# A change to a kernel

A Trainium2 kernel in raw Bass. Each change is traced through the code before it is run; then its result is given, and at the end why.

## The inputs

From the reference program:

~~~python
kernel_name = 'mk_gnn_ffn_d4_gnn_r8_fc1d30'
~~~

The reference program's inputs, by name, type and shape:

~~~text
x: float32 [512, 512]
src: int32 [8704]
dst: int32 [8704]
edge_attr_2: float32 [8704, 2]
edge_weight: float32 [8704]
L0_gnn_Wq: float32 [512, 512]
L0_gnn_bq: float32 [512]
L0_gnn_Wk: float32 [512, 512]
L0_gnn_bk: float32 [512]
L0_gnn_Wv: float32 [512, 512]
L0_gnn_bv: float32 [512]
L0_gnn_Wo: float32 [512, 512]
L0_gnn_bo: float32 [512]
L0_ffn_ln1_g: float32 [512]
L0_ffn_ln1_b: float32 [512]
L0_ffn_Wq: float32 [512, 512]
L0_ffn_bq: float32 [512]
L0_ffn_Wk: float32 [512, 512]
L0_ffn_bk: float32 [512]
L0_ffn_Wv: float32 [512, 512]
L0_ffn_bv: float32 [512]
L0_ffn_Wo: float32 [512, 512]
L0_ffn_bo: float32 [512]
L0_ffn_gate_W: float32 [512, 8]
L0_ffn_gate_b: float32 [8]
L0_ffn_W1: float32 [8, 512, 2048]
L0_ffn_b1: float32 [8, 2048]
L0_ffn_W2: float32 [8, 2048, 512]
L0_ffn_b2: float32 [8, 512]
L1_gnn_Wl: float32 [3, 512, 512]
L1_gnn_bl: float32 [3, 512]
L1_gnn_Wr: float32 [3, 512, 512]
L1_gnn_br: float32 [3, 512]
L1_gnn_We: float32 [3, 2, 512]
L1_gnn_att: float32 [3, 512]
L1_gnn_b_out: float32 [3, 512]
L1_gnn_gamma: float32 [3, 512]
L1_gnn_beta: float32 [3, 512]
L1_ffn_ln_g: float32 [512]
L1_ffn_ln_b: float32 [512]
L1_ffn_attn_w: float32 [512, 512]
L1_ffn_attn_b: float32 [512]
L1_ffn_gate_w: float32 [8, 512]
L1_ffn_fc1_w: float32 [8, 2048, 512]
L1_ffn_fc1_b: float32 [8, 2048]
L1_ffn_fc2_w: float32 [8, 512, 2048]
L1_ffn_fc2_b: float32 [8, 512]
L1_ffn_next_w: float32 [512, 512]
L1_ffn_next_b: float32 [512]
L2_gnn_weight: float32 [512, 512]
L2_gnn_bias: float32 [512]
L2_ffn_gate_w: float32 [512, 16]
L2_ffn_w1: float32 [16, 512, 256]
L2_ffn_b1: float32 [16, 256]
L2_ffn_w2: float32 [16, 256, 512]
L2_ffn_b2: float32 [16, 512]
L2_ffn_sw1: float32 [512, 256]
L2_ffn_sb1: float32 [256]
L2_ffn_sw2: float32 [256, 512]
L2_ffn_sb2: float32 [512]
L3_gnn_gate_W: float32 [512, 4]
L3_gnn_gate_b: float32 [4]
L3_gnn_Wl: float32 [4, 2, 512, 512]
L3_gnn_bl: float32 [4, 2, 512]
L3_gnn_Wr: float32 [4, 2, 512, 512]
L3_ffn_router_w: float32 [8, 512]
L3_ffn_w_gate: float32 [8, 512, 1024]
L3_ffn_w_up: float32 [8, 512, 1024]
L3_ffn_w_down: float32 [8, 1024, 512]
~~~

## The kernel

This version passes the check below. Parts that the changes do not touch are left out, as marked.

~~~python
from contextlib import ExitStack
import concourse.bass as bass
import numpy as np
from concourse import mybir
F32 = mybir.dt.float32
F16 = mybir.dt.float16
BF16 = mybir.dt.bfloat16
I32 = mybir.dt.int32
U32 = mybir.dt.uint32
F32R = mybir.dt.float32r
ALU = mybir.AluOpType
ACT = mybir.ActivationFunctionType
AX = mybir.AxisListType
P = 128
N = 512
D = 512
T = N // P
EDGES = 8704
ET = EDGES // P
EB = ET + T
EA = EB + T
# ... lines 22 to 24 left out
EXPERTS = 8
NEG = -1e30
EPS = 1e-5
FAR = 2.0 ** 50
# ... lines 29 to 36 left out
class Ticker:
    def __init__(self, sem):
        self.sem, self.base = sem, 0
    def at(self, n):
        return self.base + n
# ... lines 42 to 47 left out
    def link(self, ins):
        self.n += 1
        ins.then_inc(self.t.sem, 1)
        self.eng.wait_ge(self.t.sem, self.t.at(self.n) + self.loop)
# ... lines 52 to 57 left out
def bcast(v, n=P):
    return v.rearrange("(a d) -> a d", a=1).to_broadcast([n, v.shape[0]])
def sb(c, k, name, shape, dt=F32, side=None):
    k.uid += 1
    return c.enter_context(k.nc.sbuf_tensor(f"{name}_{k.uid}", shape, dt, side=side))
# ... lines 63 to 71 left out
    for ticker, n in pairs:
# ... lines 73 to 129 left out
        ch = Chain(v, k.dve_step)
# ... lines 131 to 210 left out
def split3(v, ch, parts, value, rest):
    ch.link(v.tensor_copy(parts[0], value))
    ch.link(v.tensor_tensor(rest, value, parts[0], ALU.subtract))
    ch.link(v.tensor_copy(parts[1], rest))
    ch.link(v.tensor_tensor(rest, rest, parts[1], ALU.subtract))
    return v.tensor_copy(parts[2], rest)
# ... lines 217 to 220 left out
class Adjacency:
# ... lines 222 to 229 left out
    def run(self, edges, early):
        k = self.k
        with ExitStack() as c:
            parts = sb(c, k, "parts", [P, ET, 7], BF16)
            rest = sb(c, k, "rest", [P, ET, 2])
            oh_s, oh_d = [[sb(c, k, n, [P, N], BF16) for _ in range(self.AHEAD)] for n in ("oh_s", "oh_d")]
            stats, mv = sb(c, k, "stats", [P, T, 6]), sb(c, k, "mv", [P, T, 2])
# ... lines 237 to 361 left out
def layernorm(k, x, rows, cols, gain=None, relu=False, early=None, gain_loaded=None):
    nc = k.nc
    with ExitStack() as c:
        stats = sb(c, k, "stats", [P, T, 6])
# ... lines 366 to 420 left out
    def __init__(self, k, c, x, rows, cols, gain=None, gain_loaded=None):
        self.k, self.x, self.rows, self.cols, self.gain, self.gain_loaded = k, x, rows, cols, gain, gain_loaded
        self.stats, self.root, self.normed, self.turned, self.cols_v, self.cols_a = signals(
            c, k, "norm_stats", "norm_root", "normed_rows", "norm_turned", "norm_cols_v", "norm_cols_a")
        self.st, self.mv, self.rstd = sb(c, k, "stats", [P, T, 6]), sb(c, k, "mv", [P, T, 2]), sb(c, k, "rstd", [P, T])
    def vector(self, v):
        k, x, rows, mv, rstd, gain = self.k, self.x, self.rows, self.mv, self.rstd, self.gain
        ch = Chain(v, k.dve_step)
# ... lines 429 to 473 left out
def mm_rows(pe, k, bank, cols, w, start=True, stop=True):
# ... lines 475 to 479 left out
def mm_cols(pe, k, bank, w, cols, start=True, stop=True):
# ... lines 481 to 485 left out
def attention(k, w, mask, base, out, more=None, counts=None, edges=None):
# ... lines 487 to 489 left out
    with ExitStack() as c:
        W = [sb(c, k, f"w{j}", [P, T, D]) for j in range(4)]
# ... lines 492 to 494 left out
        E = sb(c, k, "e", [P, 4, 2, N])
# ... lines 496 to 680 left out
class Routing:
    def __init__(self, k, c, cols, gate, bias, width, how, choices):
        self.k, self.cols, self.gate, self.bias, self.width, self.how = k, cols, gate, bias, width, how
# ... lines 684 to 690 left out
        self.at = sb(c, k, "at", [P, T, 8], U32)
# ... lines 692 to 698 left out
    def tensor(self, pe, bank=0):
        k, width = self.k, self.width
        pe.wait_ge(k.gate_loaded.sem, k.gate_loaded.at(32 if self.bias is not None else 16))
# ... lines 702 to 711 left out
        lg, mx, sm, top, at, atf, masks, wt = (self.lg, self.mx, self.sm, self.top, self.at, self.atf, self.masks,
                                               self.wt)
        ch = Chain(v, k.dve_step)
# ... lines 715 to 753 left out
    def scalar(self, a, bank=0):
        k = self.k
        a.wait_ge(k.gate_mm.sem, k.gate_mm.at(1))
        a.activation(self.logits_at[0:self.width, :], k.ps[0:self.width, bank, :], ACT.Copy).then_inc(k.gate_rows.sem, 1)
# ... lines 758 to 765 left out
class RoutedFfn:
    def __init__(self, k, c, r, norm, granules, w, hidden, gated, spread, result, beside=None, spare=None, y=None):
# ... lines 768 to 771 left out
        self.kept = [Ticker(k.c.enter_context(k.nc.semaphore(f"ffn_kept{granules}_{u}"))) for u in range(2)]
# ... lines 773 to 816 left out
    def first_weights(self, sp, g, e):
# ... lines 818 to 821 left out
        for at, ticker in ((0, k.ffn_first[u]), (half, k.ffn_second[u])):
            for q, m in enumerate((w["Wg"], w["Wu"]) if self.gated else (w["W1"],)):
                sp.dma_start(self.W1[u][q][:, :, at:at + half], m[bass.ds(e, 1)].rearrange(
                    "a (k p) n -> p (a k) n", p=P)[:, :, at:at + half]).then_inc(ticker.sem, 16)
# ... lines 826 to 959 left out
    def scalar(self, a):
# ... lines 961 to 964 left out
        def step(g):
# ... lines 966 to 968 left out
            for q in range(quads):
                a.wait_ge(k.ffn_mm.sem, k.ffn_mm.at(quads * g + q + 1))
                if self.gated:
# ... lines 972 to 974 left out
                    if q == quads - 1:
# ... lines 976 to 978 left out
                        a.activation(self.y[u], k.ps[:, 5 + u, :], ACT.Copy).then_inc(k.ffn_y.sem, 1)
# ... lines 980 to 1002 left out
        ch = Chain(v, k.dve_step)
# ... lines 1004 to 1009 left out
        n_e, before = k.ps[:, 2, 0:EXPERTS], k.ones[:, 0:EXPERTS]
# ... lines 1011 to 1032 left out
        ch = Chain(v, k.dve_step)
# ... lines 1034 to 1102 left out
        ch = Chain(v, k.dve_step)
# ... lines 1104 to 1123 left out
    def pool(self, gp):
# ... lines 1125 to 1136 left out
        first = EXPERTS - 1
# ... lines 1138 to 1145 left out
        if self.beside is not None:
            for q in range(self.quads):
                gp.wait_ge(k.ffn_hidden.sem, k.ffn_hidden.at(self.quads * first + q + 1))
# ... lines 1149 to 1151 left out
        last = gp.value_load(self.own_i[0:1, G + 1:G + 2], min_val=first, max_val=G - 1)
# ... lines 1153 to 1155 left out
        self.further(gp, last, first, G - 1, keep, after)
# ... lines 1157 to 1162 left out
    def run(self):
# ... lines 1164 to 1184 left out
        done(*[(t[u], n * halves[u]) for t, n in zip((k.ffn_first, k.ffn_second, k.ffn_third),
                                                      self.counts()) for u in range(2)],
             (self.first_places, 1), *[(x, 1) for x in (self.last_placed, self.last_turned, self.last_cols)],
             (self.last_added, T), (self.summed, 0 if self.out is None else T),
             (k.stored[0], 0 if self.out is None else 16 * T), (k.ffn_tok[0], 16 * (halves[0] - 1)), (k.ffn_tok[1], 16 * halves[1]),
             *[(k.ffn_back[q][t], 16) for q in range(choices) for t in range(T)],
             (k.emptied, 16 * (G - 1)), (k.chosen, 1), (k.ranks, 1), (k.placed_tokens, 1), (k.owned, 1),
             (k.ffn_sent, 16 * T * choices), (k.ffn_turned, G), (k.ffn_cols, G), (k.ffn_mm, quads * G),
             (k.ffn_hidden, quads * G), (k.ffn_out, G), (k.ffn_y, G), (k.ffn_act, quads * G if self.gated else 0))
class Gat:
# ... lines 1195 to 1214 stand in the diff
             "tile_cols", "aggregated")
        self.oht, self.pen = [sb(c, k, n, [P, EA * P], BF16) for n in ("oht", "pen")]
        spare = ahead.spare
        self.eaT = spare[:, 4096:4096 + self.QUADS * P // 2].bitcast(BF16)
        self.we = spare[:, 5312:5312 + 3 * D // 2].bitcast(BF16).rearrange("p (l n) -> p l n", l=3)
        self.pick = sb(c, k, "pick", [P, EA, T])
        self.dst_far = sb(c, k, "dst_far", [P, EA])
# ... lines 1222 to 1228 left out
        self.eac, self.L, self.sdot, self.me = [sb(c, k, n, [P, EA]) for n in ("eac", "L", "sdot", "me")]
# ... lines 1230 to 1234 left out
        room = ahead.room
# ... lines 1236 to 1238 left out
        self.r = [room[:, 4096 + u * D:4096 + (u + 1) * D] for u in range(QUAD)]
        weights = [room[:, 0:3072]] * 2 + [self.oht[:, 0:6144].bitcast(F32)]
        self.os, self.dh, self.dl = [[[w[:, b + u * n // 2:b + (u + 1) * n // 2].bitcast(F16) for u in range(DEEP)]
                                      for w in weights] for b, n in ((0, N), (DEEP * N // 2, P), (DEEP * (N + P) // 2, P))]
        tiles = [room[:, 5120:7168]] * 2 + [self.pen[:, 0:2 * T * N].bitcast(F32)]
        self.A = [[w[:, t * N:(t + 1) * N] for t in range(T)] for w in tiles]
# ... lines 1245 to 1252 stand in the diff
        self.own_f = room[:, 9472:9472 + EA]
        self.w_in, self.w_rest, self.w_br = room[0:72, 9664:9728], room[0:72, 9728:9792], room[0:24, 9888:9952]
        self.w3 = [room[0:72, 9792 + 32 * q:9824 + 32 * q].bitcast(BF16) for q in range(3)]
    def at(self, words, i, width):
        if i < T:
            return width * i
        x, s = words[i // WORD], 2 * (i % WORD) - {P: 0, D: 2}[width]
        return (x >> s if s > 0 else x << -s if s < 0 else x) & (width * (T - 1))
    def words(self, eng, first=0, last=EW):
        return [eng.value_load(self.k.words[0:1, w:w + 1], min_val=0, max_val=P * T ** WORD - 1)
                for w in range(first, last)]
    def layer_in(self, sp, l):
        k = self.k
        for j, m in enumerate(("L1_gnn_Wl", "L1_gnn_Wr")):
            if l:
                done_with = (self.xl_done, self.xr_done)[j]
# ... lines 1269 to 1272 left out
        for dst, m in ((self.bl, k.i["L1_gnn_bl"][l]),
                       (self.b_out, k.i["L1_gnn_b_out"][l]), (self.web[:, 0, :], k.i["L1_gnn_We"][l, 0]),
                       (self.web[:, 1, :], k.i["L1_gnn_We"][l, 1])):
            sp.dma_start(dst, bcast(m)).then_inc(self.vectors.sem, 16)
    def gains_in(self, sp, l):
        k = self.k
        for j, m in enumerate(("L1_gnn_gamma", "L1_gnn_beta")):
            sp.dma_start(self.gain[:, j, :], bcast(k.i[m][l])).then_inc(self.gain_rows.sem, 16)
            if l < self.LAYERS - 1:
                sp.dma_start(self.gain_c[:, j, :], k.i[("gat_gc", "gat_bc")[j]][l]).then_inc(self.gain_cols.sem, 16)
    def sync(self, sp):
        k = self.k
        for to, m in ((self.w_in[0:24, :], "L1_gnn_bl"), (self.w_br, "L1_gnn_br")):
            sp.dma_start(to, k.i[m].rearrange("l (a n) -> (l a) n", n=64)).then_inc(self.we_in.sem, 16)
        sp.dma_start(self.w_in[24:72, :], k.i["L1_gnn_We"].rearrange("l c (a n) -> (l c a) n", n=64)
# ... lines 1288 to 1293 stand in the diff
        sp.wait_ge(self.we_stored.sem, self.we_stored.at(48))
        for g in range(4):
            for j, q in enumerate((0, 1, 0, 2, 0, 1)):
                sp.dma_start(self.we[32 * g + 2 * j:32 * g + 2 * j + 2, :, :],
                             k.we_d[q, 3 * D:9 * D].rearrange("(l c n) -> c l n", l=3, c=2)
                             ).then_inc(self.we_loaded.sem, 16)
            sp.dma_start(self.we[32 * g + 12:32 * g + 15, :, :], k.we_d[:, 0:3 * D].rearrange("q (l n) -> q l n", l=3)
                         ).then_inc(self.we_loaded.sem, 16)
        for l in range(self.LAYERS):
            for t in range(T):
                sp.wait_ge(self.rows_ready.sem, self.rows_ready.at(T * l + t + 1))
                sp.dma_start(k.xl_d[t * P:(t + 1) * P, :], self.XL[:, t, :]).then_inc(self.rows_stored.sem, 16)
# ... lines 1306 to 1311 left out
            if l < self.LAYERS - 1:
                sp.dma_start(self.att, bcast(k.i["L1_gnn_att"][l + 1])).then_inc(self.vectors.sem, 16)
        sp.wait_ge(self.product.sem, self.product.at(EA * self.LAYERS))
        sp.wait_ge(self.linear.sem, self.linear.at(self.QUADS * self.LAYERS))
        self.ahead.first(sp)
    def pool(self, gp):
        k = self.k
        gp.memset(self.eap[:, :, 15:32], 0.0)
        gp.memset(self.eap[:, :, 12:15], 1.0).then_inc(k.pool_step.sem, 1)
        for l in range(self.LAYERS):
# ... lines 1322 to 1327 stand in the diff
                gp.indirect_dma_start(self.G[:, u, :], None, k.xl_d,
                                      bass.IndirectOffsetOnAxis(ap=k.src_i[:, i:i + 1].bitcast(U32), axis=0)
                                      ).then_inc(k.pool_slot[u].sem, 16)
    def landed(self, eng, l, i):
# ... lines 1332 to 1337 left out
    def tensor(self, pe):
        k = self.k
        pe.wait_ge(self.dst_out.sem, self.dst_out.at(1))
        pe.transpose(k.psb[0:EA, 7, 0:P], self.dstb, k.identb[:]).then_inc(self.dst_turned.sem, 1)
# ... lines 1342 to 1349 left out
    def turn_rows(self, pe, l, t):
        k = self.k
        pe.wait_ge(self.normed.sem, self.normed.at(T * l + t + 1))
        if l:
            pe.wait_ge(self.tile_cols.sem, self.tile_cols.at(T * l))
        for f in range(T):
# ... lines 1356 to 1385 stand in the diff
        pe.wait_ge(self.matrix[0].sem, self.matrix[0].at(16 * (l + 1)))
        for t in range(T):
            for f in range(T):
                if t == 0:
                    pe.wait_ge(self.cols.sem, self.cols.at(T * l + f + 1))
# ... lines 1391 to 1404 stand in the diff
                              start=(f == 0), stop=(f == T - 1))
            m.then_inc(self.xr_done.sem, 1)
    def edge_products(self, pe, l):
        k = self.k
        words = self.words(pe)
        pe.wait_ge(self.rows_ready.sem, self.rows_ready.at(T * (l + 1)))
        if l == 0:
            pe.wait_ge(self.we_loaded.sem, self.we_loaded.at(16 * 28))
        for two in range(0, EA, 2):
            for i in (two, two + 1):
# ... lines 1415 to 1422 left out
                pe.matmul(k.ps[:, (i + T) % DEEP, :], self.eaT[32 * g:32 * g + 15, q * P:(q + 1) * P],
# ... lines 1424 to 1492 left out
    def scalar(self, a):
# ... lines 1494 to 1496 left out
        a.wait_ge(self.dst_turned.sem, self.dst_turned.at(1))
        a.activation(self.dstT[0:EA, :], k.psb[0:EA, 7, 0:P], ACT.Copy).then_inc(self.dst_rows.sem, 1)
        for l in range(self.LAYERS):
            if l:
                a.wait_ge(self.gain_cols.sem, self.gain_cols.at(32 * l))
            for f in range(T):
                a.wait_ge(self.turned.sem, self.turned.at(T * l + f + 1))
                if l:
                    m = a.activation(k.NT[:, f, :], k.ps[:, f, :], ACT.Relu, scale=self.gain_c[:, 0, f:f + 1],
                                     bias=self.gain_c[:, 1, f:f + 1])
                else:
                    m = a.activation(k.NT[:, f, :], k.ps[:, f, :], ACT.Copy)
                m.then_inc(self.cols.sem, 1)
            for t in range(T):
# ... lines 1511 to 1527 stand in the diff
            for i in range(EA):
                if i >= DEEP:
                    a.wait_ge(self.added.sem, self.added.at(EA * l + i - DEEP + 1))
                a.activation(self.dh[l][i % DEEP], self.pen[:, i * P:(i + 1) * P], ACT.Relu, scale=-1.0,
                             bias=self.L[:, i:i + 1]).then_inc(self.high.sem, 1)
            a.wait_ge(self.added.sem, self.added.at(EA * (l + 1)))
            for t in range(T):
                a.activation(self.A[l][t], k.ps[:, T + t, :], ACT.Copy, accum_out=self.den[:, t:t + 1]
                             ).then_inc(self.tile_out.sem, 1)
            for t in range(T):
                self.roots(a, l + 1, t)
    def roots(self, a, n, t):
# ... lines 1540 to 1562 stand in the diff
        for t in range(T):
            last = v.bn_stats(self.st[:, t, :], k.X[:, t, :])
        ch.link(last)
        for t in range(T):
            v.bn_aggr(self.mv[:, t, :], self.st[:, t, :]).then_inc(self.stats.sem, 1)
# ... lines 1568 to 1573 stand in the diff
        for l in range(self.LAYERS):
            self.biases(v, l)
            self.edge_logits(v, l, self.source_rows(v, l))
            self.edge_weights(v, l)
            self.gather_up(v, l)
        ch.close()
    def normalise(self, v, n, t, rows):
        v.wait_ge(self.root.sem, self.root.at(T * n + t + 1))
        self.ch.link(v.reciprocal(self.rstd[:, t:t + 1], self.rstd[:, t:t + 1]))
        v.tensor_scalar(self.k.N[:, t, :], rows[:, t, :], self.mv[:, t, 0:1], self.rstd[:, t:t + 1],
# ... lines 1584 to 1592 stand in the diff
        v.wait_ge(self.we_in.sem, self.we_in.at(48))
# ... lines 1594 to 1607 stand in the diff
        for q in range(2):
            last = v.scalar_tensor_tensor(self.xr[:, q, :], self.web[:, q, :], 0.2, self.att, ALU.mult, ALU.mult,
                                          accum_out=self.wc[:, q:q + 1])
        ch.link(last)
        v.tensor_scalar(self.att8, self.att, 0.8, None, ALU.mult)
        v.tensor_tensor(self.b_out, self.b_out, self.bl, ALU.add)
        ch.link(v.tensor_scalar(self.eac[:], k.ea[:, :, 0], self.wc[:, 0:1], None, ALU.mult))
        ch.link(v.memset(self.M[:], -NEG))
        ch.link(v.scalar_tensor_tensor(self.eac[:], k.ea[:, :, 1], self.wc[:, 1:2], self.eac[:], ALU.mult, ALU.add))
    def base(self, v, l, step):
        k, ch = self.k, self.ch
        if step == 0:
            v.wait_ge(self.turned.sem, self.turned.at(T * (l + 1)))
            if l:
                v.wait_ge(self.gain_rows.sem, self.gain_rows.at(32 * l))
# ... lines 1623 to 1633 left out
    def source_rows(self, v, l):
        k, ch = self.k, self.ch
# ... lines 1636 to 1644 left out
        for t in range(T):
            bank, parts = k.ps[:, t, :], [self.XP[:, q, t, :] for q in range(2)]
            v.wait_ge(self.xr_done.sem, self.xr_done.at(T * l + t + 1))
# ... lines 1648 to 1652 left out
    def edge_logits(self, v, l, words):
# ... lines 1654 to 1668 left out
        def logits(i):
            v.wait_ge(self.dotted.sem, self.dotted.at(EA * l + i))
            v.wait_ge(self.linear.sem, self.linear.at(self.QUADS * l + i // QUAD))
            v.tensor_tensor(self.L[:, i - QUAD:i], self.part[:], self.sdot[:, i - QUAD:i], ALU.add
                            ).then_inc(self.logit.sem, 1)
        def lowest(i):
            at = self.at(words, i, P)
            v.wait_ge(self.logit.sem, self.logit.at(self.QUADS * l + i // QUAD + 1))
            if l == 0:
                v.wait_ge(self.pens.sem, self.pens.at(i + 1))
# ... lines 1679 to 1704 left out
    def edge_weights(self, v, l):
        k, ch, h = self.k, self.ch, EA // 2
# ... lines 1707 to 1709 left out
        split3(v, ch, [self.mp[:, :, q] for q in range(3)], self.mc[:], self.mrest[:]).then_inc(self.low_parts.sem, 1)
# ... lines 1711 to 1722 left out
        v.tensor_scalar(self.L[:], self.L[:], 0.0, None, ALU.min).then_inc(self.shifted.sem, 1)
# ... lines 1724 to 1727 left out
        v.tensor_copy(self.L[:], self.hi16[:]).then_inc(self.halves.sem, 1)
        ch.link(v.scalar_tensor_tensor(self.me[:], self.me[:], EX_SCALE, self.hi16[:], ALU.mult, ALU.subtract))
        for i in range(EA):
# ... lines 1731 to 1734 left out
            v.tensor_scalar(self.dl[l][i % DEEP], k.ramp[:, 0:P], k.dst_f[:, i:i + 1], self.me[:, i:i + 1],
                            ALU.is_equal, ALU.mult).then_inc(self.chosen.sem, 1)
    def gather_up(self, v, l):
        k, ch = self.k, self.ch
# ... lines 1739 to 1744 left out
        for t in range(T):
# ... lines 1746 to 1749 left out
            v.bn_aggr(self.mv[:, t, :], self.st[:, t, :]).then_inc(self.stats.sem, 1)
# ... lines 1751 to 1753 left out
    def finish(self, v, l, t):
        k, ch, rows = self.k, self.ch, self.k.N[:, t, :]
# ... lines 1756 to 1758 left out
        if t == 0:
            v.wait_ge(self.gain_rows.sem, self.gain_rows.at(32 * (l + 1)))
        ch.link(v.scalar_tensor_tensor(rows, rows, self.mv[:, t, 0:1], self.gain[:, 0, :], ALU.subtract, ALU.mult))
        v.wait_ge(self.root.sem, self.root.at(T * (l + 1) + t + 1))
        ch.link(v.reciprocal(self.rstd[:, t:t + 1], self.rstd[:, t:t + 1]))
        v.scalar_tensor_tensor(rows, rows, self.rstd[:, t:t + 1], self.gain[:, 1, :], ALU.mult, ALU.add
                               ).then_inc(self.normed.sem, 1)
        v.wait_ge(self.normed.sem, self.normed.at(T * (l + 1) + t + 1))
        ch.link(v.scalar_tensor_tensor(k.X[:, t, :], rows, 0.0, k.X[:, t, :], ALU.max, ALU.add))
        ch.link(v.bn_stats(self.ahead.st[:, t, :], k.X[:, t, :]))
        last = v.bn_aggr(self.ahead.mv[:, t, :], self.ahead.st[:, t, :])
        if t == T - 1:
            ch.link(last)
def gat(k, edges, ahead):
    with ExitStack() as c:
        g = Gat(k, c, c, edges, ahead)
        with k.nc.Block() as block:
# ... lines 1776 to 1785 left out
            def _(a):
                g.scalar(a)
            @block.vector
            def _(v):
# ... lines 1790 to 1796 stand in the diff
                                    g.tile_turned, g.tile_cols, g.aggregated)],
             *[(x, EA * L) for x in (g.product, g.dotted, g.low, g.widened, g.chosen, g.high, g.added)],
             (g.summed, EA // 2 * L))
        done((k.pool_step, 1), (k.counted, 2), (k.ranked, 1), (k.scattered, 16 * ET), (k.sorted, 16),
# ... lines 1801 to 1809 left out
class Positional:
    FF = 2048
    HT = FF // P
    def __init__(self, k, c):
        self.k, self.c = k, c
        self.st, self.mv = [sb(c, k, n, [P, T, m], side="right") for n, m in (("st", 6), ("mv", 2))]
        room = sb(c, k, "w1", [P, 2 * T * self.FF], side="right")
        self.room = room[:]
        self.room_at = k.nc.sbuf_top
        self.W1 = [room[:, u * T * self.FF:(u + 1) * T * self.FF].rearrange("p (f n) -> p f n", f=T) for u in range(2)]
        self.W2 = [sb(c, k, "w2", [P, self.HT, D], side="right")]
        self.spare = self.W2[0][:].rearrange("p s n -> p (s n)")
    def first(self, sp):
        self.load_first(sp, 0)
        self.load_second(sp, 0, experts=(0,))
    def room_second(self):
        self.W2.append(sb(self.c, self.k, "w2", [P, self.HT, D], side="right"))
    def load_first(self, sp, j, q=None):
        k = self.k
        for q in range(T) if q is None else (q,):
            for u in range(2):
                o = slice(q * 512, (q + 1) * 512)
                sp.dma_start(self.W1[u][:, :, o], rows_of(k.i["fc1T"][2 * j + u])[:, :, o]
                             ).then_inc(k.pos_first[u][q].sem, 16)
    def load_second(self, sp, j, q=None, experts=(0, 1)):
        k = self.k
        for q in range(T) if q is None else (q,):
            for u in experts:
                o = slice(q * T, (q + 1) * T)
                sp.dma_start(self.W2[u][:, o, :], rows_of(k.i["fc2T"][2 * j + u])[:, o, :]
                             ).then_inc(k.pos_second[u][q].sem, 16)
def positional_ffn(k, c, x):
# ... lines 1842 to 1847 left out
    with ExitStack() as c:
# ... lines 1849 to 1853 left out
        XA, W = sb(c, k, "xa", [P, T, N]), sb(c, k, "w", [P, T, D])
# ... lines 1855 to 1863 left out
        with k.nc.Block() as block:
            @block.sync
            def _(sp):
# ... lines 1867 to 1877 left out
                for j in range(1, PAIRS):
# ... lines 1879 to 1881 left out
                    if j == PAIRS - 1:
                        sp.wait_ge(biased.sem, biased.at(j))
                        sp.dma_start(nb, bcast(i_["L1_ffn_next_b"])).then_inc(k.loaded.sem, 16)
# ... lines 1885 to 1888 left out
            def _(pe):
                keep_busy(pe, k, 7, 9)
                for g in range(2):
                    for t in range(T):
                        pe.wait_ge(normed.sem, normed.at(T * g + t + 1))
                        for f in range(T):
                            m = pe.transpose(k.ps[:, T * g + f, t * P:(t + 1) * P], rows[g][:, t, f * P:(f + 1) * P],
                                             k.ident[:])
                            if t == T - 1:
                                m.then_inc(turned.sem, 1)
# ... lines 1899 to 1909 left out
                def first(j, q):
# ... lines 1911 to 1972 left out
            def _(a):
                for g in range(2):
                    if g:
                        a.wait_ge(stats.sem, stats.at(1))
                    a.activation(rstd[:, g, :], var[:] if g else x.mv[:, :, 1], ACT.Sqrt, bias=k.eps[:, 0:1]).then_inc(root.sem, 1)
                    if g:
                        a.wait_ge(k.loaded.sem, k.loaded.at(80))
                    for f in range(0, T, 1 + g):
                        a.wait_ge(turned.sem, turned.at(T * g + f + 1))
                        if g == 0:
                            a.activation(k.NT[:, f, :], k.ps[:, f, :], ACT.Copy).then_inc(cols_a.sem, 1)
                        else:
                            a.activation(N2T[:, f, :], k.ps[:, T + f, :], ACT.Identity, bias=gc[:, 1, f:f + 1],
                                         scale=gc[:, 0, f:f + 1]).then_inc(cols_a.sem, 1)
# ... lines 1987 to 1989 left out
                for n in range(T * PAIRS):
# ... lines 1991 to 1994 left out
                    for s in range(T):
                        for u in range(2):
                            m = a.activation(hT[:, T * q + s, u * SL:(u + 1) * SL],
                                             k.ps[:, 4 + q % 2, s * P + u * SL:s * P + (u + 1) * SL], ACT.Gelu,
                                             bias=b1[:, 2 * j + u, T * q + s:T * q + s + 1])
# ... lines 2000 to 2003 left out
            def _(v):
                ch = Chain(v, k.dve_step)
                v.wait_ge(root.sem, root.at(1))
                ch.link(v.reciprocal(rstd[:, 0, :], rstd[:, 0, :]))
                ch.link(v.tensor_tensor(var[:], x.mv[:, :, 1], rstd[:, 0, :], ALU.mult))
                v.tensor_tensor(var[:], var[:], rstd[:, 0, :], ALU.mult).then_inc(stats.sem, 1)
                for g in range(2):
                    if g:
                        v.wait_ge(root.sem, root.at(2))
                        ch.link(v.reciprocal(rstd[:, 1, :], rstd[:, 1, :]))
                        ch.link(v.tensor_tensor(rstd[:, 1, :], rstd[:, 1, :], rstd[:, 0, :], ALU.mult))
                    for t in range(T):
                        v.tensor_scalar(rows[g][:, t, :], k.X[:, t, :], x.mv[:, t, 0:1], rstd[:, g, t:t + 1],
                                        ALU.subtract, ALU.mult).then_inc(normed.sem, 1)
                v.wait_ge(k.loaded.sem, k.loaded.at(80))
                for f in (1, 3):
                    v.wait_ge(turned.sem, turned.at(T + f + 1))
# ... lines 2021 to 2075 left out
def graph_conv(k, beside):
    nc = k.nc
    AHEAD = 12
    with ExitStack() as c:
# ... lines 2080 to 2083 left out
        W, bias = sb(c, k, "w", [P, T, D]), sb(c, k, "bias", [P, D])
        sup, AT = sb(c, k, "sup", [P, T, D]), sb(c, k, "at", [P, T, N])
        rest = sb(c, k, "rest", [P, EB])
# ... lines 2087 to 2094 left out
        with nc.Block() as block:
            @block.sync
            def _(sp):
                sp.dma_start(W[:], rows_of(k.i["L2_gnn_weight"])).then_inc(k.loaded.sem, 16)
                sp.dma_start(bias[:], bcast(k.i["L2_gnn_bias"])).then_inc(k.loaded.sem, 16)
# ... lines 2100 to 2145 left out
            def _(a):
                a.activation(rstd[:], k.row_mv[:, :, 1], ACT.Sqrt, bias=k.eps[:, 0:1]).then_inc(k.conv_root.sem, 1)
# ... lines 2148 to 2157 left out
                for f in (0, 2):
                    a.wait_ge(k.conv_turned.sem, k.conv_turned.at(f + 1))
                    a.activation(k.NT[:, f, :], k.ps[:, f, :], ACT.Copy).then_inc(k.conv_cols_a.sem, 1)
                for i in range(1, EB):
                    weigh(i)
                    if i % 4 == 0 and i // 4 <= T:
                        t = i // 4 - 1
                        a.wait_ge(k.conv_out.sem, k.conv_out.at(t + 1))
                        a.activation(sup[:, t, :], k.ps[:, T + t, :], ACT.Copy).then_inc(k.sup_out.sem, 1)
                a.wait_ge(k.conv_added.sem, k.conv_added.at(EB))
                for f in (0, 2):
                    a.activation(AT[:, f, :], k.ps[:, f, :], ACT.Copy).then_inc(k.at_a.sem, 1)
# ... lines 2170 to 2214 left out
class ExpertChoice:
    E, CAP, FF = 16, 32, 256
    HT, GE = FF // P, P // CAP
    GROUPS = E // GE
    AHEAD = 3
    def __init__(self, k, c):
        E, CAP, FF, HT, GROUPS = self.E, self.CAP, self.FF, self.HT, self.GROUPS
# ... lines 2222 to 2247 left out
def expert_choice_ffn(k, x):
    nc = k.nc
    E, CAP, FF, HT, GE, GROUPS = x.E, x.CAP, x.FF, x.HT, x.GE, x.GROUPS
    with ExitStack() as c:
# ... lines 2252 to 2256 left out
        val, at, at_f = sb(c, k, "val", [E, CAP]), sb(c, k, "at", [E, CAP], U32), sb(c, k, "at_f", [E, CAP])
# ... lines 2258 to 2265 left out
        layernorm(k, k.X, k.N, k.NT, early=lambda sp: x.group(sp, 2))
        with nc.Block() as block:
# ... lines 2268 to 2274 left out
            def _(pe):
# ... lines 2276 to 2280 left out
                def turn(g):
                    pe.wait_ge(k.pool_slot[g].sem, k.pool_slot[g].at(16))
                    if g:
                        pe.wait_ge(k.turned[0].sem, k.turned[0].at(g))
# ... lines 2285 to 2289 left out
                def first(g):
                    u = g % x.AHEAD
                    pe.wait_ge(k.turned[0].sem, k.turned[0].at(g + 1))
# ... lines 2293 to 2302 left out
                def second(g):
                    u = g % x.AHEAD
                    pe.wait_ge(k.exped.sem, k.exped.at(g + 1))
                    if g:
                        pe.wait_ge(k.turned[1].sem, k.turned[1].at(g))
# ... lines 2308 to 2310 left out
                    pe.wait_ge(k.turned[1].sem, k.turned[1].at(g + 1))
# ... lines 2312 to 2409 left out
            def _(a):
# ... lines 2411 to 2416 left out
                for g in range(GROUPS + 1):
                    if g < GROUPS:
# ... lines 2419 to 2421 left out
                        a.activation(tokT[g % 2][:].rearrange("p f n -> p (f n)"), k.ps[:, 4, :], ACT.Copy
                                     ).then_inc(k.turned[0].sem, 1)
                        a.wait_ge(k.maxed.sem, k.maxed.at(g + 1))
                        a.activation(h[g % 2][:], h[g % 2][:], ACT.Gelu_apprx_tanh).then_inc(k.exped.sem, 1)
                    if g:
# ... lines 2427 to 2429 left out
                        a.activation(hT[(g - 1) % 2][:].rearrange("p s n -> p (s n)"), k.ps[:, 7, 0:HT * P],
                                     ACT.Copy).then_inc(k.turned[1].sem, 1)
# ... lines 2432 to 2443 left out
def sage(k):
    nc, i_ = k.nc, k.i
    E = 4
    with ExitStack() as c:
# ... lines 2448 to 2453 left out
        W = [[sb(c, k, "w", [P, T, D]) for _ in range(4)] for _ in range(2)]
# ... lines 2455 to 2471 left out
        with nc.Block() as block:
# ... lines 2473 to 2524 left out
            def _(a):
                norm.scalar(a)
                for t in range(T):
                    a.wait_ge(neighbors.sem, neighbors.at(t + 1))
                    a.activation(A0[:, t, :], k.ps[:, T + t, :], ACT.Copy).then_inc(meant.sem, 1)
# ... lines 2530 to 2569 left out
def program(nc, i, y):
    with ExitStack() as c:
        k = Kernel(nc, i, c)
        (k.loaded, k.mm, k.ready, k.copied, k.maxed, k.exped, k.probs, k.tp, k.av, k.heads, k.out,
         k.dve_step, k.pool_step, k.valued) = [Ticker(c.enter_context(nc.semaphore(n))) for n in (
             "loaded", "mm", "ready", "copied", "maxed", "exped", "probs", "tp", "av", "heads", "out",
             "dve_step", "pool_step", "valued")]
        k.slot = [Ticker(c.enter_context(nc.semaphore(f"slot{j}"))) for j in range(6)]
        k.pool_slot = [Ticker(c.enter_context(nc.semaphore(f"pool_slot{j}"))) for j in range(FAR_AHEAD)]
        k.turned = [Ticker(c.enter_context(nc.semaphore(f"turned{j}"))) for j in range(2)]
        k.counted, k.ranked, k.scattered, k.sorted = [Ticker(c.enter_context(nc.semaphore(n))) for n in (
            "counted", "ranked", "scattered", "sorted")]
        k.pos_first, k.pos_second = [[[Ticker(c.enter_context(nc.semaphore(f"{n}{u}{q}"))) for q in range(T)]
                                      for u in range(2)] for n in ("position_first", "position_second")]
        k.gate_loaded, k.gate_mm, k.gate_rows, k.gate_turned, k.gate_ready, k.gate_exped = [Ticker(c.enter_context(nc.semaphore(n))) for n in (
            "gate_loaded", "gate_mm", "gate_rows", "gate_turned", "gate_ready", "gate_exped")]
        k.gain_loaded = Ticker(c.enter_context(nc.semaphore("gain_loaded")))
        k.hidden_turned, k.ec_shared, k.ec_bias = [Ticker(c.enter_context(nc.semaphore(n))) for n in (
            "hidden_turned", "choice_shared", "choice_bias")]
        k.ec_first, k.ec_second = [[Ticker(c.enter_context(nc.semaphore(f"{n}{j}"))) for j in range(3)]
                                   for n in ("choice_first", "choice_second")]
        k.ffn_first, k.ffn_second, k.ffn_third, k.ffn_tok = [
            [Ticker(c.enter_context(nc.semaphore(f"{n}{u}"))) for u in range(2)] for n in (
                "ffn_first", "ffn_second", "ffn_third", "ffn_tok")]
        k.ffn_back = [[Ticker(c.enter_context(nc.semaphore(f"ffn_back{q}{t}"))) for t in range(T)] for q in range(2)]
        k.emptied, k.ffn_sent = [Ticker(c.enter_context(nc.semaphore(n))) for n in ("emptied", "ffn_sent")]
        k.stored = [Ticker(c.enter_context(nc.semaphore(f"stored{j}"))) for j in range(2)]
        k.ps = c.enter_context(nc.psum_tensor("ps", [P, 8, 512], F32))
        k.psb = k.ps[:].bitcast(BF16)
        k.X, k.N, k.NT, k.Cn = [sb(c, k, n, [P, T, D]) for n in ("X", "N", "NT", "Cn")]
        k.ident, k.ones, k.before = [sb(c, k, n, [P, P]) for n in ("ident", "ones", "before")]
        k.identb, k.onesb, k.beforeb = [sb(c, k, n, [P, P], BF16) for n in ("identb", "onesb", "beforeb")]
        k.zrow, k.ramp_f, k.ramp = sb(c, k, "zrow", [P, N]), sb(c, k, "ramp_f", [P, N]), sb(c, k, "ramp", [P, N], F16)
        k.node_i, k.node_f = sb(c, k, "node_i", [P, T], I32), sb(c, k, "node_f", [P, T])
# ... lines 2604 to 2606 left out
        k.src_f, k.dst_f = sb(c, k, "src_f", [P, EA]), sb(c, k, "dst_f", [P, EA])
        k.ea = sb(c, k, "ea", [P, EA, 2])
        k.inv_deg, k.has_out = sb(c, k, "inv_deg", [P, T]), sb(c, k, "has_out", [P, T])
        k.eps = sb(c, k, "eps", [P, 1])
# ... lines 2611 to 2616 stand in the diff
        k.at_d, k.val_d = nc.dram_tensor("at_d", (N,), I32).ap(), nc.dram_tensor("val_d", (N,), F32).ap()
        spread, result = [nc.dram_tensor(n, (G3 * P, D), F32).ap() for n in ("spread_d", "result_d")]
        cp = c.enter_context(ExitStack())
        with ExitStack() as ce:
            cs = ce.enter_context(ExitStack())
# ... lines 2622 to 2634 left out
            with ExitStack() as c1:
# ... lines 2636 to 2638 left out
                def gains(sp):
                    for x, m in zip(gb, ("L0_ffn_ln1_g", "L0_ffn_ln1_b")):
                        sp.dma_start(x, bcast(i[m])).then_inc(k.gain_loaded.sem, 16)
# ... lines 2642 to 2666 left out
def kernel(**inputs):
# ... lines 2668 to 2672 left out
    def turned(w):
# ... lines 2674 to 2697 left out
~~~

## The check

Each version is built for the chip and then run in the instruction-level simulator with its race detector on. The run must end, and the outputs must be finite and agree with the reference within bounds. A version can fail by a data race, a semaphore race, a deadlock, NaN or inf, wrong values, a read of memory that it has not written, or a refusal by the build. The simulator fills memory that was never written with NaN and refuses most reads of bytes that still belong to an earlier tile.

## Change 1, to the kernel above

~~~diff
--- before.py
+++ after.py
@@ -1195,20 +1195,22 @@
     LAYERS = 3
     QUADS = EA // QUAD
     GROUP = 4 * P
-    JOBS = 3 + QUADS
-    GROUPS = (0, 6, 12, 17, JOBS)
+    JOBS = 3
+    PIECE = EA // 4
+    PENS = 6
     def __init__(self, k, c, c_edges, edges, ahead):
         self.k, self.edges, self.ahead = k, edges, ahead
         nc = k.nc
-        (self.vectors, self.gain_rows, self.gain_cols, self.we_in, self.we_stored, self.we_loaded, self.rows_stored,
+        self.dst_back = [Ticker(k.c.enter_context(nc.semaphore(f"dst_back{q}"))) for q in range(4)]
+        (self.dst_stored, self.vectors, self.gain_rows, self.gain_cols, self.we_in, self.we_stored, self.we_loaded, self.rows_stored,
          *self.matrix) = [Ticker(k.c.enter_context(nc.semaphore(n))) for n in (
-             "gat_vectors", "gain_rows", "gain_cols", "we_in", "we_stored", "we_loaded", "rows_stored", "gat_wl", "gat_wr")]
-        (self.we_split, self.dst_out, self.dst_turned, self.dst_rows, self.ea_parts, self.job, self.job_v, self.job_a,
-         self.squared, self.stats, self.root, self.normed, self.turned, self.cols, self.xl_done, self.xr_done,
+             "dst_stored", "gat_vectors", "gain_rows", "gain_cols", "we_in", "we_stored", "we_loaded", "rows_stored", "gat_wl", "gat_wr")]
+        (self.we_split, self.dst_out, self.dst_turned, self.dst_rows, self.ea_parts, self.job, self.job_a,
+         self.owners, self.far, self.stats, self.root, self.normed, self.turned, self.cols, self.xl_done, self.xr_done,
          self.rows_ready, self.xr_parts, self.product, self.summed, self.dotted, self.linear, self.logit,
          self.low, self.widened, self.rows_copied, self.pens, self.low_turned, self.low_parts, self.looked_up, self.shifted, self.exped, self.halves,
          self.chosen, self.high, self.added, self.tile_out, self.tile_turned, self.tile_cols, self.aggregated) = signals(
-             c, k, "we_split", "dst_out", "dst_turned", "dst_rows", "ea_parts", "job", "job_v", "job_a", "squared",
+             c, k, "we_split", "dst_out", "dst_turned", "dst_rows", "ea_parts", "job", "job_a", "owners", "far",
              "stats", "root", "normed", "gat_turned", "gat_cols", "xl_done", "xr_done", "rows_ready", "xr_parts",
              "product", "summed", "dotted", "linear", "logit", "low", "widened", "rows_copied", "pens", "low_turned", "low_parts",
              "looked_up", "shifted", "gat_exped", "halves", "chosen", "high", "added", "tile_out", "tile_turned",
@@ -1245,8 +1247,8 @@
         self.G = room[:, 7168:7168 + FAR_AHEAD * ROW].rearrange("p (u n) -> p u n", u=FAR_AHEAD)
         self.eap = room[:, 7168:7168 + EA * 16].bitcast(BF16).rearrange("p (i c) -> p i c", c=32)
         self.dstb = room[:, 8448:8448 + EA // 2].bitcast(BF16)
-        self.dstT, self.minus = room[:, 4096:4096 + P // 2].bitcast(BF16), room[:, 4160:4161]
-        self.sq = [room[:, 3072 + u * N:3072 + (u + 1) * N] for u in range(2)]
+        self.dstT = room[:, 4096:4096 + P // 2].bitcast(BF16)
+        self.dst_all = room[:, 11520:11520 + EA * P // 2].bitcast(BF16)
         self.p3 = [room[:, 8704 + q * EA:8704 + (q + 1) * EA].bitcast(BF16).rearrange("p (i c) -> p i c", c=2)
                    for q in range(3)]
         self.rest = room[:, 9216:9216 + 2 * EA].rearrange("p (i c) -> p i c", c=2)
@@ -1288,6 +1290,12 @@
                      ).then_inc(self.we_in.sem, 16)
         sp.dma_start(self.att, bcast(k.i["L1_gnn_att"][0])).then_inc(self.vectors.sem, 16)
         self.layer_in(sp, 0)
+        sp.wait_ge(self.dst_rows.sem, self.dst_rows.at(1))
+        sp.dma_start(k.dst_d.rearrange("(i p) -> i p", p=P), self.dstT[0:EA, :]).then_inc(self.dst_stored.sem, 16)
+        sp.wait_ge(self.dst_stored.sem, self.dst_stored.at(16))
+        for q in range(4):
+            o = slice(q * self.PIECE * P, (q + 1) * self.PIECE * P)
+            sp.dma_start(self.dst_all[:, o], bcast(k.dst_d[o])).then_inc(self.dst_back[q].sem, 16)
         sp.wait_ge(self.we_split.sem, self.we_split.at(1))
         for q in range(3):
             sp.dma_start(k.we_d[q].rearrange("(p n) -> p n", n=64), self.w3[q]).then_inc(self.we_stored.sem, 16)
@@ -1322,6 +1330,8 @@
             gp.wait_ge(self.rows_stored.sem, self.rows_stored.at(16 * T * (l + 1)))
             for i in range(T, EA):
                 u = (i - T) % FAR_AHEAD
+                if l == 0 and i == T:
+                    gp.wait_ge(self.owners.sem, self.owners.at(4))
                 if i >= T + FAR_AHEAD:
                     gp.wait_ge(self.product.sem, self.product.at(EA * l + i - FAR_AHEAD + 1))
                     gp.wait_ge(self.linear.sem, self.linear.at(self.QUADS * l + (i - FAR_AHEAD) // QUAD + 1))
@@ -1356,30 +1366,14 @@
             m = pe.transpose(k.ps[:, f, t * P:(t + 1) * P], k.N[:, t, f * P:(f + 1) * P], k.ident[:])
             if t == T - 1:
                 m.then_inc(self.turned.sem, 1)
-    def freed(self, pe, n):
-        if n >= T:
-            ticker, count = self.emptier(n - T)
-            pe.wait_ge(ticker.sem, ticker.at(count))
-    def emptier(self, n):
-        if n < 3:
-            return self.job_a, n + 1
-        q = n - 3
-        return (self.job_a, 4 + q // 2) if q % 2 else (self.job_v, 1 + q // 2)
-    def jobs(self, pe, first, last):
-        k = self.k
-        for n in range(first, last):
-            self.freed(pe, n)
-            if n < 3:
-                pe.wait_ge(self.ea_parts.sem, self.ea_parts.at(1))
-                for j in range(min(8, self.QUADS - 8 * n)):
-                    q = 8 * n + j
-                    m = pe.transpose(k.psb[:, n % T, j * P:(j + 1) * P],
-                                     self.eap[:, 4 * q:4 * q + 4, :].rearrange("p i c -> p (i c)"), k.identb[:])
-            else:
-                for u in range(4):
-                    i = 4 * (n - 3) + u
-                    m = pe.matmul(k.ps[:, n % T, u * P:(u + 1) * P], k.identb[0:EA, i:i + 1].to_broadcast([EA, P]),
-                                  self.dstT[0:EA, :], start=True, stop=True)
+    def jobs(self, pe):
+        k = self.k
+        pe.wait_ge(self.ea_parts.sem, self.ea_parts.at(1))
+        for n in range(self.JOBS):
+            for j in range(min(8, self.QUADS - 8 * n)):
+                q = 8 * n + j
+                m = pe.transpose(k.psb[:, n, j * P:(j + 1) * P],
+                                 self.eap[:, 4 * q:4 * q + 4, :].rearrange("p i c -> p (i c)"), k.identb[:])
             m.then_inc(self.job.sem, 1)
     def rows(self, pe, l):
         k = self.k
@@ -1391,14 +1385,11 @@
                 m = pe.matmul(k.ps[:, T + t, :], k.NT[:, f, t * P:(t + 1) * P], self.W[0][:, f, :],
                               start=(f == 0), stop=(f == T - 1))
             m.then_inc(self.xl_done.sem, 1)
-            if l == 0:
-                if t == 0:
-                    pe.wait_ge(self.dst_rows.sem, self.dst_rows.at(1))
-                self.jobs(pe, self.GROUPS[t], self.GROUPS[t + 1])
+            if l == 0 and t == 0:
+                self.jobs(pe)
         pe.wait_ge(self.matrix[1].sem, self.matrix[1].at(16 * (l + 1)))
         if l == 0:
-            pe.wait_ge(self.job_v.sem, self.job_v.at((self.QUADS + 1) // 2))
-            pe.wait_ge(self.job_a.sem, self.job_a.at(3 + self.QUADS // 2))
+            pe.wait_ge(self.job_a.sem, self.job_a.at(self.JOBS))
         for t in range(T):
             for f in range(T):
                 m = pe.matmul(k.ps[:, t, :], k.NT[:, f, t * P:(t + 1) * P], self.W[1][:, f, :],
@@ -1511,17 +1502,22 @@
                 a.wait_ge(self.xl_done.sem, self.xl_done.at(T * l + t + 1))
                 a.activation(self.XL[:, t, 0:D], k.ps[:, T + t, :], ACT.Copy).then_inc(self.rows_copied.sem, 1)
                 if l == 0:
-                    self.empty_jobs(a, self.GROUPS[t], self.GROUPS[t + 1])
+                    if t == 0:
+                        self.empty_jobs(a)
+                        a.wait_ge(self.far.sem, self.far.at(1))
+                    if t < T - 1:
+                        self.penalties(a, t * self.PENS, (t + 1) * self.PENS)
             if l:
                 a.wait_ge(self.aggregated.sem, self.aggregated.at(T * l))
             for i in range(EA):
                 if i >= DEEP:
                     a.wait_ge(self.product.sem, self.product.at(EA * l + i - DEEP + 1))
+                if l == 0 and i % self.PIECE == 0:
+                    a.wait_ge(self.owners.sem, self.owners.at(i // self.PIECE + 1))
                 a.activation(self.wide[:, i % DEEP, :], self.oht[:, i * P:(i + 1) * P], ACT.Copy
                              ).then_inc(self.widened.sem, 1)
-                if l == 0:
-                    a.activation(self.pen[:, i * P:(i + 1) * P], k.ramp[:, 0:P], ACT.Square, scale=FAR,
-                                 bias=self.dst_far[:, i:i + 1]).then_inc(self.pens.sem, 1)
+                if l == 0 and i >= (T - 1) * self.PENS:
+                    self.penalties(a, i, i + 1)
             a.wait_ge(self.shifted.sem, self.shifted.at(l + 1))
             a.activation(self.me[:], self.L[:], ACT.Exp).then_inc(self.exped.sem, 1)
             a.wait_ge(self.halves.sem, self.halves.at(l + 1))
@@ -1540,23 +1536,16 @@
         a.wait_ge(self.stats.sem, self.stats.at(T * n + t + 1))
         a.activation(self.rstd[:, t:t + 1], self.mv[:, t, 1:2], ACT.Sqrt, bias=self.k.eps[:, 0:1]
                      ).then_inc(self.root.sem, 1)
-    def empty_jobs(self, a, first, last):
-        k = self.k
-        for n in range(first, last):
-            if self.emptier(n)[0] is not self.job_a:
-                continue
+    def penalties(self, a, first, last):
+        for i in range(first, last):
+            a.activation(self.pen[:, i * P:(i + 1) * P], self.k.ramp[:, 0:P], ACT.Square, scale=FAR,
+                         bias=self.dst_far[:, i:i + 1]).then_inc(self.pens.sem, 1)
+    def empty_jobs(self, a):
+        k = self.k
+        for n in range(self.JOBS):
             a.wait_ge(self.job.sem, self.job.at(n + 1))
-            if n < 3:
-                w = min(8, self.QUADS - 8 * n) * P
-                a.activation(self.eaT[:, n * 8 * P:n * 8 * P + w], k.psb[:, n % T, 0:w], ACT.Copy
-                             ).then_inc(self.job_a.sem, 1)
-            else:
-                q = n - 3
-                sq = self.sq[q // 2 % 2]
-                a.activation(sq, k.ps[:, n % T, :], ACT.Square, bias=self.minus).then_inc(self.squared.sem, 1)
-                a.wait_ge(self.squared.sem, self.squared.at(q // 2 + 1))
-                a.activation(self.oht[:, q * self.GROUP:(q + 1) * self.GROUP], sq, ACT.Relu, scale=-1.0,
-                             bias=k.ones[:, 0:1]).then_inc(self.job_a.sem, 1)
+            w = min(8, self.QUADS - 8 * n) * P
+            a.activation(self.eaT[:, n * 8 * P:n * 8 * P + w], k.psb[:, n, 0:w], ACT.Copy).then_inc(self.job_a.sem, 1)
     def vector(self, v):
         k = self.k
         self.ch = ch = Chain(v, k.dve_step)
@@ -1568,6 +1557,7 @@
         v.memset(self.XL[:, :, D + 1:ROW], 0.0)
         self.edges.unpack(v, ch)
         v.tensor_copy(self.dstb, k.dst_f[:]).then_inc(self.dst_out.sem, 1)
+        v.tensor_scalar(self.dst_far[:], k.dst_f[:], -FAR, None, ALU.mult).then_inc(self.far.sem, 1)
         for t in range(T):
             self.normalise(v, 0, t, k.X)
         self.tables(v)
@@ -1584,9 +1574,8 @@
                         ALU.subtract, ALU.mult).then_inc(self.normed.sem, 1)
     def tables(self, v):
         k, ch = self.k, self.ch
-        split3(v, ch, self.p3, k.ea[:], self.rest)
+        ch.link(split3(v, ch, self.p3, k.ea[:], self.rest))
         v.wait_ge(k.pool_step.sem, k.pool_step.at(1))
-        ch.link(v.tensor_scalar(self.minus, k.node_f[:, 0:1], -1.0, None, ALU.mult))
         for j, q in enumerate((0, 0, 1, 0, 2, 1)):
             last = v.tensor_copy(self.eap[:, :, 2 * j:2 * j + 2], self.p3[q])
         last.then_inc(self.ea_parts.sem, 1)
@@ -1594,14 +1583,13 @@
         ch.link(v.tensor_tensor(self.w_in[0:24, :], self.w_in[0:24, :], self.w_br, ALU.add))
         split3(v, ch, self.w3, self.w_in, self.w_rest).then_inc(self.we_split.sem, 1)
         ch.link(v.tensor_copy(self.own_f, k.own[:]))
-        v.tensor_scalar(self.dst_far[:], k.dst_f[:], -FAR, None, ALU.mult)
         for b in range(T):
             v.tensor_scalar(self.pick[:, :, b], self.own_f, float(b), None, ALU.is_equal)
-        for q in range(0, self.QUADS, 2):
-            n = q + 3
-            v.wait_ge(self.job.sem, self.job.at(n + 1))
-            v.tensor_scalar(self.oht[:, q * self.GROUP:(q + 1) * self.GROUP], k.ps[:, n % T, :], k.node_f[:, 0:1],
-                            None, ALU.is_equal).then_inc(self.job_v.sem, 1)
+        for q in range(4):
+            o = slice(q * self.PIECE * P, (q + 1) * self.PIECE * P)
+            v.wait_ge(self.dst_back[q].sem, self.dst_back[q].at(16))
+            v.tensor_scalar(self.oht[:, o], self.dst_all[:, o], k.node_f[:, 0:1], None, ALU.is_equal
+                            ).then_inc(self.owners.sem, 1)
     def biases(self, v, l):
         k, ch = self.k, self.ch
         v.wait_ge(self.vectors.sem, self.vectors.at(80 * (l + 1)))
@@ -1790,7 +1778,7 @@
                 g.vector(v)
         L, Q = g.LAYERS, g.QUADS
         done((g.we_split, 1), (g.dst_out, 1), (g.dst_turned, 1), (g.dst_rows, 1), (g.ea_parts, 1), (g.job, g.JOBS),
-             (g.job_a, 12), (g.job_v, 10), (g.squared, 9), (g.stats, T * (L + 1)), (g.root, T * (L + 1)),
+             (g.job_a, g.JOBS), (g.owners, 4), (g.far, 1), (g.stats, T * (L + 1)), (g.root, T * (L + 1)),
              (g.normed, T * (L + 1)), (g.low_turned, L), (g.low_parts, L), (g.looked_up, 2 * L), (g.shifted, L),
              (g.exped, L), (g.halves, L), (g.linear, Q * L), (g.logit, Q * L), (g.pens, EA),
              *[(x, T * L) for x in (g.turned, g.rows_copied, g.cols, g.xl_done, g.xr_done, g.rows_ready, g.xr_parts, g.tile_out,
@@ -2611,6 +2599,7 @@
         k.row_st, k.row_mv = sb(c, k, "row_st", [P, T, 6]), sb(c, k, "row_mv", [P, T, 2])
         G0, G3 = (N + EXPERTS * (P - 1)) // P, (2 * N + EXPERTS * (P - 1)) // P
         k.xl_d = nc.dram_tensor("xl_d", (N, ROW), F32).ap()
+        k.dst_d = nc.dram_tensor("dst_d", (EA * P,), BF16).ap()
         k.we_d = nc.dram_tensor("we_d", (3, 9 * D), BF16).ap()
         k.edges_d = nc.dram_tensor("edges_d", (EB * P, WORDS), F32).ap()
         k.rows_d = nc.dram_tensor("rows_d", (N, D), F32).ap()
~~~

### Trace

1. Hunks in order.
 - Constants: `JOBS = 3`, `PIECE = EA // 4`, `PENS = 6`. New semaphores `dst_back[0..3]`, `dst_stored`, `owners` and `far`; `job_v` and `squared` go.
 - Views: `minus` and `sq` go. `dst_all = room[:, 11520:11520 + EA * P // 2]` arrives.
 - `sync`: store of `dstT` to `dst_d`, then four broadcast loads.
 - `pool`: wait on `owners` at 4 before the first gather.
 - `tensor`: `jobs` keeps only the three transposes, banks 0 to 2; the `dst_rows` and `job_v` waits go.
 - `scalar`: `empty_jobs` has three copies, and `penalties` moves partly earlier.
 - `vector`: `dst_far` moves up with `far`; `oht` is built in four pieces from `dst_all`.
 - `done` is updated, and `dst_d` is allocated in DRAM.

2. Sizes. ET = 8704/128 = 68, EB = 72, EA = 76, QUADS = 19, PIECE = 19, and 4 * 19 = 76 leaves no rest. `room` has 2*4*2048 = 16384 words. `dst_all` takes 76*128/2 = 4864 words, and 11520 + 4864 = 16384, so it ends exactly at the end. The slices `o` are 2432 bf16 elements wide: 0, 2432, 4864, 7296, ending at 9728 = 76*128. All in bounds.

3. Does the round trip give the same one-hot? The old matmul broadcast row i of `dstT` to all partitions, then compared it with the partition number. Now `k.dst_d.rearrange("(i p) -> i p", p=P)` puts dstT[i, p] at i*128+p, and `bcast(k.dst_d[o])` repeats it on 128 partitions. `oht[:, i*128+e]` is `dst == node_f[:, 0:1]`, the same equation on the same bf16 numbers. The two DMA sides are both bf16, so there is no cast on the sync queue. The source step of 0 is a read, and the Trainium skill's DMA page allows a source to repeat.

4. DMA order. Store: `sp.wait_ge(self.dst_rows.sem, self.dst_rows.at(1))`, incremented by the ScalarE copy that writes `dstT[0:EA, :]`. The loads read DRAM that the store writes; two DMAs on one queue are not ordered by the queue, says the Trainium skill's DMA page. The line `sp.wait_ge(self.dst_stored.sem, self.dst_stored.at(16))` holds the full count, and only one DMA increments it. Each load has its own `dst_back[q]`, so no two in-flight loads share a count. VectorE waits for 16 on each. No semaphore race.

5. Is `dstT` (room words 4096 to 4160) overwritten before the store reads it? `self.r[0]` begins at 4096 and belongs to the edge stage. VectorE enters it after `tables`, which waited `dst_back`, itself issued after `dst_stored`. If another engine writes `r`, it depends on rows from VectorE after that. The old `minus` at 4160 is gone with both of its readers.

6. Does `dst_all` meet other views? `os/dh/dl` use 0 to 3072, `r` 4096 to 6144, `A` 5120 to 7168, `eap` 7168 to 8384, `dstb` 8448 to 8486, `p3` up to 8932, `rest` 9216 to 9368, `own_f` 9472 to 9548, and the `w_*` views end at 9952. Of `Gat`'s other printed views only `G`, from 7168 on, can reach 11520. Its writer is the gather, and `if l == 0 and i == T: gp.wait_ge(self.owners.sem, self.owners.at(4))` comes before the first one. The fourth `owners` increment is on the last compare that reads `dst_all`. Later layers do not use `dst_all`. Views in lines 1222 to 1238 are left out and cannot be checked.

7. Could the queues lock? VectorE: `dst_out`, `far`, normalise (waits `root`), `tables` (`pool_step`, `we_in` at 48, then `dst_back`). Sync: the `we_in` loads and `layer_in(sp, 0)` are issued first, then it waits `dst_rows`. That needs ScalarE's copy, which needs `dst_turned` from PE, which needs `dst_out`. None of these waits on `tables`. The sync wait for `we_split` follows, and VectorE produces it before waiting `dst_back[0]`; sync does not need it to issue the loads. No cycle.

8. PE and ScalarE in layer 0. PE at t = 0: four matmuls in bank 4, `xl_done`, then `jobs` waits `ea_parts` and transposes into banks 0, 1, 2. ScalarE had read these banks for `k.NT`; PE waited `cols` up to 4 in `if t == 0`. ScalarE: `xl_done` 1, copy, `empty_jobs` waits `job` 1, 2, 3, then `far`. The copies cover 1024, 1024 and 384 columns, 2432 = 19*128, which fills `eaT`. PE then waits `job_a` at 3 before the xr matmuls write banks 0 to 3. The old wait sums 12 and 10 vanish with their jobs. `ea_parts` depends on VectorE alone and the Pool memset.

9. The removed `dst_rows` wait on PE guarded bank 7, read by ScalarE in `k.psb[0:EA, 7, 0:P]`. PE writes bank 7 at t = 3 of xl. PE waited `cols`, whose activation follows the `dstT` copy on ScalarE; the Trainium skill's PSUM page states that the ScalarE queue is strict FIFO. The order holds.

10. The removed `job_v` wait also covered PE reads of `oht`. Who still orders them? ScalarE widening waits `owners.at(i // PIECE + 1)` at i = 0, 19, 38, 57, for 1, 2, 3, 4; columns of i = 18 end at 19*128, inside piece 0. Direct PE reads, if any, come after `pe.wait_ge(self.rows_ready.sem, self.rows_ready.at(T * (l + 1)))`. `source_rows` is a VectorE function called after `tables`; the line that increments `rows_ready` is left out. With VectorE as its writer the compares are earlier in that FIFO. Later lookups wait on `low_parts`, a VectorE signal after them.

11. Penalties: t = 0, 1, 2 write 0-5, 6-11, 12-17; the loop writes i = 18 to 75, one each. The total is 76 and `(g.pens, EA)` agrees. `lowest(i)` waits `pens.at(i + 1)`; order is ascending throughout. `dst_far` is read after `far.at(1)`. Its source `k.dst_f` is the same operand that the neighbouring `tensor_copy(self.dstb, k.dst_f[:])` reads; whether unpack links its last write is in left-out lines. The printed overlays on `pen` are `A` of layer 2 only. ScalarE's later read of `pen` in `dh` comes after `shifted`, and VectorE had waited all `pens` before it.

12. VectorE chain: `ch.link(split3(...))` waits for the last part before the `eap` copies read it; `split3` returns the instruction, so the link is legal. It replaces the link formerly carried by `minus`. The `oht` compares in `tables` read DMA data and `node_f`, written long before.

13. Semaphore ends: `owners` 4, `far` 1, `job` 3 and `job_a` 3 match `done`. `dst_stored` and `dst_back` live on `k.c` and are used once from zero; their absence from the printed `done` leaves no later wait exposed. `far` and `owners` reach their totals before the block ends.

14. Nothing found fails. The riskiest new access is the broadcast into `dst_all` under the gather's slots in `G`; the Pool wait on `owners.at(4)` closes it. Remaining doubt lies in left-out views of `room` and in left-out PE reads of `oht`. The forecast is a pass.

Verdict before the run: it passes the check (chance of passing: 83 in 100).

### Result

The version passed the check. It also gave the right result on a Trainium2 chip.

## Why change 1 passed

A near version failed with a data race:

~~~text
RaceCondition: Single-core race (core 0)
READ(w1_172) without proper synchronization with prior op WRITE(w1_172) which is DVE instruction #656, but this READ is only synchronized with DVE instructions through #655.
Prior Instruction I-16046 : DVE TensorCopy wait:S[dve_step]>=130 out=[dt.bfloat16@w1_172_set+17712:[[32768, 128], [1, 152]]] in=[dt.float32@w1_172_set+9216:[[16384, 128], [1, 152]]] 
Current Instruction I-16052 : DVE TensorCopy out=[dt.bfloat16@w1_172_set+14344:[[32768, 128], [32, 76], [1, 2]]] in=[dt.bfloat16@w1_172_set+17712:[[32768, 128], [1, 152]]] 
~~~

From that version to this one (the hunks that bear on the fault; 5 others are left out):

~~~diff
--- before.py
+++ after.py
@@ -1573,5 +1575,5 @@
     def tables(self, v):
         k, ch = self.k, self.ch
-        split3(v, ch, self.p3, k.ea[:], self.rest)
+        ch.link(split3(v, ch, self.p3, k.ea[:], self.rest))
         v.wait_ge(k.pool_step.sem, k.pool_step.at(1))
         for j, q in enumerate((0, 0, 1, 0, 2, 1)):
~~~

The change removes `ch.link(v.tensor_scalar(self.minus, ...))` from `tables`. Although `minus` has nothing to do with the edge parts, that link stood between the last copy of `split3` and the `eap` copies, and made VectorE wait on `dve_step` after it. The new `ch.link(split3(v, ch, self.p3, k.ea[:], self.rest))` puts the wait on the last copy itself.

The near version has a bare `split3(...)` there. Its message gives the write at bf16 offset 17712, which is word 8856 = 8704 + 2 * 76, so `self.p3[2]`. The reader I-16052 writes at 14344 = 14336 + 8, the start of `eap` plus column 2j for j = 4, the trip with q = 2. It was synchronized only through DVE instruction #655, and the write is #656. The rule comes from the message and a skill page: the Trainium skill's VectorE page says that the drain does not make a same-engine read-after-write safe.

The early penalties also need `dst_far`; `far` orders ScalarE behind its write. Whether the near version has that wait is not shown in its printed hunk, and its message does not name `dst_far`. `dst_all` is held by `dst_stored`, `dst_back[q]` and Pool's wait on `owners` at 4.

The trace in hindsight. The forecast was right. Step 12 decided it, naming the link "formerly carried by `minus`"; step 11 closed `dst_far` with `far.at(1)`. Step 5 is false in "gone with both of its readers": `minus` had one reader, the `ACT.Square` with `bias=self.minus`. Step 8 is false in "`ea_parts` depends on VectorE alone and the Pool memset": `normalise` runs before `tables` and waits `root`, which ScalarE increments; those increments need no PE job, so no cycle follows. Step 1 is loose in "the three transposes": three jobs are kept, and they hold 19 transposes. Step 9 gives only bank 7 as what the removed `dst_rows` wait guarded; it also ordered the deleted job matmuls, which read `self.dstT[0:EA, :]`, behind the ScalarE copy. Steps 6, 10 and 11 rested partly on left-out lines: other views of `room`, the increment of `rows_ready`, the last write of `dst_f`. The pass settles these doubts for the simulator, and the chip run gave the right result.

To carry over. When a change deletes a linked VectorE instruction, for same-engine read-after-write list the unlinked writes before it that its wait also covered, and check that each later VectorE reader still has a wait that covers the write, or an explicit drain after it.
